# A change to a kernel

A Trainium2 kernel in raw Bass. Each change is traced through the code before it is run; then its result is given, and at the end why.

## The inputs

From the reference program:

~~~python
kernel_name = 'mk_gnn_resnorm_d1_gnn_r8_a45830'
_drawn_inputs = setup_inputs
def setup_inputs(seed: int=0):
    np.random.seed(seed)
    _w = jnp.asarray
    def _rec_inputs():
        import jax
        import jax.numpy as jnp
        _gk = jax.random.key(seed)
        x = -0.000202 + 1 * jax.random.normal(jax.random.fold_in(_gk, 1), (6250, 128), jnp.float32)
        src = jax.random.randint(jax.random.fold_in(_gk, 2), (200000,), 0, 6250, jnp.int32)
        dst = jax.random.randint(jax.random.fold_in(_gk, 3), (200000,), 0, 6250, jnp.int32)
        _o = jnp.argsort(dst, stable=True)
        src = src[_o]
        dst = dst[_o]
        edge_type_3 = jax.random.randint(jax.random.fold_in(_gk, 12), (200000,), 0, 3, jnp.int32)
        return (x, src, dst, edge_type_3)
    x, src, dst, edge_type_3 = _rec_inputs()
    def _L0_gnn_setup():
        import jax, jax.numpy as jnp
        import numpy as np
        N_NODES = 6250
        N_EDGES = 37500
        INPUT_DIM = 128
        HIDDEN_DIM = 256
        NUM_HEADS = 8
        HEAD_DIM = HIDDEN_DIM // NUM_HEADS
        NUM_EDGE_TYPES = 3
        key = jax.random.key(seed)
        ks = jax.random.split(key, 12)
        s_in = 1.0 / np.sqrt(INPUT_DIM)
        s_hid = 1.0 / np.sqrt(HIDDEN_DIM)
        return {'node_features': jax.random.normal(ks[0], (N_NODES, INPUT_DIM), jnp.float32), 'edges': jax.random.randint(ks[1], (N_EDGES, 2), 0, N_NODES), 'edge_types': jax.random.randint(ks[2], (N_EDGES,), 0, NUM_EDGE_TYPES), 'Wq': jax.random.normal(ks[3], (HIDDEN_DIM, INPUT_DIM), jnp.float32) * s_in, 'bq': jax.random.normal(ks[4], (HIDDEN_DIM,), jnp.float32) * s_in, 'Wk': jax.random.normal(ks[5], (HIDDEN_DIM, INPUT_DIM), jnp.float32) * s_in, 'bk': jax.random.normal(ks[6], (HIDDEN_DIM,), jnp.float32) * s_in, 'Wv': jax.random.normal(ks[7], (HIDDEN_DIM, INPUT_DIM), jnp.float32) * s_in, 'bv': jax.random.normal(ks[8], (HIDDEN_DIM,), jnp.float32) * s_in, 'edge_emb': jax.random.normal(ks[9], (NUM_EDGE_TYPES, HIDDEN_DIM), jnp.float32), 'Wo': jax.random.normal(ks[10], (INPUT_DIM, HIDDEN_DIM), jnp.float32) * s_hid, 'bo': jax.random.normal(ks[11], (INPUT_DIM,), jnp.float32) * s_hid}
    _L0_gnn_all = _L0_gnn_setup()
    _L0_gnn_in = {k: v for k, v in _L0_gnn_all.items() if k in ('Wq', 'bq', 'Wk', 'bk', 'Wv', 'bv', 'edge_emb', 'Wo', 'bo')}
    del _L0_gnn_all
    return {'x': x, 'src': src, 'dst': dst, 'edge_type_3': edge_type_3, 'L0_gnn_Wq': _L0_gnn_in['Wq'], 'L0_gnn_bq': _L0_gnn_in['bq'], 'L0_gnn_Wk': _L0_gnn_in['Wk'], 'L0_gnn_bk': _L0_gnn_in['bk'], 'L0_gnn_Wv': _L0_gnn_in['Wv'], 'L0_gnn_bv': _L0_gnn_in['bv'], 'L0_gnn_edge_emb': _L0_gnn_in['edge_emb'], 'L0_gnn_Wo': _L0_gnn_in['Wo'], 'L0_gnn_bo': _L0_gnn_in['bo']}
def setup_inputs(seed=0):
    import zlib
    import numpy as np
    out = dict(_drawn_inputs(seed))
    spreads = {}
    factors = {'L0_gnn_bq': 5.462, 'L0_gnn_bk': 5.102}
    for name, (base, spread) in spreads.items():
        noise = np.random.default_rng([zlib.crc32(name.encode()), seed]).standard_normal(out[name].shape)
        drawn = base * np.exp(spread * noise) if base else spread * noise
        out[name] = jnp.asarray(drawn.astype(out[name].dtype))
    for name, factor in factors.items():
        out[name] = (out[name] * factor).astype(out[name].dtype)
    return out
~~~

## The kernel

This version passes the check below. Parts that the changes do not touch are left out, as marked.

~~~python
import numpy as np
import concourse.bass as bass
from concourse import mybir
from contextlib import ExitStack
FP32 = mybir.dt.float32
BF16 = mybir.dt.bfloat16
I32 = mybir.dt.int32
U32 = mybir.dt.uint32
ALU = mybir.AluOpType
ACT = mybir.ActivationFunctionType
AX = mybir.AxisListType
P = 128
N = 6250
E = 200000
D = 128
HD = 256
H = 8
DH = HD // H
# ... lines 19 to 22 left out
SCALE = 1.0 / float(np.sqrt(np.float32(DH)))
GT = 8
# ... lines 25 to 27 left out
HI = NT + 1
PADKEY = NT * P + P - 1
KCOLS = KINDS * NT
SLOTS = 8
BLOCKS = (E + (SLOTS - 1) * N) // SLOTS
NS = -(-BLOCKS // P)
TPS = SLOTS
SUP = P * SLOTS
BT = 4
RB = 8
BPT = 4
TROWS = N + P
def build(nc, x, src, dst, kind, wq, bq, wk, bk, wv, bv, emb, wo, bo, out):
    with ExitStack() as ctx:
        def sb(name, shape, dt=FP32, c=ctx):
            return c.enter_context(nc.sbuf_tensor(name, shape, dt))
        def sem(name):
            return ctx.enter_context(nc.semaphore(name))
# ... lines 46 to 48 left out
        rec = nc.dram_tensor("rec", [NS * SUP, 2], I32).ap()
        sums = nc.dram_tensor("sums", [TROWS, HD], FP32).ap()
        ident = sb("ident", [P, P])
        below = sb("below", [P, P])
        above = sb("above", [P, P])
        iota_row_i = sb("iota_row_i", [P, KCOLS], I32)
        iota_row = sb("iota_row", [P, KCOLS], BF16)
        part_i = sb("part_i", [P, 1], I32)
# ... lines 57 to 59 left out
        own = sb("own", [P, BPT])
        trash = sb("trash", [P, 1])
        wot = sb("wot", [P, 2, D])
        perm = sb("perm", [P, P])
# ... lines 64 to 72 left out
        DCH = sem("DCH")
        pass_sp, pass_pool, pass_pe = sem("pass_sp"), sem("pass_pool"), sem("pass_pe")
        with ExitStack() as c0:
# ... lines 76 to 86 left out
            pw = c0.enter_context(nc.psum_tensor("pw", [P, 1024], FP32))
            px = c0.enter_context(nc.psum_tensor("px", [P, 2, 512], FP32))
            pq = c0.enter_context(nc.psum_tensor("pq", [P, 2, 2, 512], FP32))
            HALF = 3 * HD // 2
# ... lines 91 to 197 left out
                def link(ins):
                    chain[0] += 1
                    ins.then_inc(DCH, 1)
                    dve.wait_ge(DCH, chain[0])
# ... lines 202 to 237 left out
        with ExitStack() as c1:
# ... lines 239 to 253 left out
            pt = c1.enter_context(nc.psum_tensor("pt", [P, 2, 512], FP32))
            hist = c1.enter_context(nc.psum_tensor("hist", [P, 512], FP32))
# ... lines 256 to 272 left out
            def _(pe):
# ... lines 274 to 284 left out
                def count(g, par):
                    pe.wait_ge(onehots, g + 1)
                    for k in range(GT):
                        last = pe.matmul(hist[:, 0:KCOLS], oh_lo[:, par, k, :], oh_kh[:, par, k, :],
# ... lines 289 to 296 left out
            def _(dve):
                chain = [0]
                def link(ins):
                    chain[0] += 1
                    ins.then_inc(DCH, 1)
                    dve.wait_ge(DCH, chain[0])
# ... lines 303 to 329 left out
                def onehot(g, par, first):
# ... lines 331 to 335 left out
                    for k in range(GT):
                        dve.tensor_scalar(oh_lo[:, par, k, :], iota_row[:, 0:P], win[:, par, 0, k:k + 1], None, ALU.is_equal)
                        last = dve.tensor_scalar(oh_kh[:, par, k, :], iota_row[:, :], win[:, par, 1, k:k + 1], None, ALU.is_equal)
# ... lines 339 to 362 left out
        with ExitStack() as c2:
# ... lines 364 to 385 left out
            block = c2.enter_context(nc.Block())
            @block.sync
            def _(sp):
                def load(g, par, first):
                    if not first:
                        sp.wait_ge(krow_read, g - 1)
                        sp.sem_inc(pass_sp, 1)
                    sp.dma_start(krow[:, par, :], key_rows[bass.ds(g * GT, GT), :].rearrange("t e -> (t e)")
                                 .unsqueeze(0).to_broadcast([P, GT * P])).then_inc(krow_in[par], 16)
# ... lines 395 to 447 left out
            def _(dve):
                chain = [0]
                def link(ins):
                    chain[0] += 1
                    ins.then_inc(DCH, 1)
                    dve.wait_ge(DCH, chain[0])
                def step(g, par, do_oh, do_sel, gs=None, early=False):
                    q = 1 - par
                    if do_oh:
                        for n, a in enumerate((key_c, dst_c, lo_c, hi_c)):
                            last = dve.tensor_copy(win2[:, par, n, :], a[:, bass.ds(g * GT, GT)])
                        link(last)
                        dve.wait_ge(krow_in[par], 16 * (g // 2 + 1) if isinstance(g, int) else 8 * (g - par) + 16)
                        link(dve.tensor_scalar(lrow[:, :], krow[:, par, :], P - 1, None, ALU.bitwise_and))
                    for k in range(GT):
                        if do_oh:
                            dve.tensor_scalar(oh_e[:, par, k, :], iota_row[:, 0:P], win2[:, par, 2, k:k + 1], None, ALU.is_equal)
                            dve.tensor_scalar(oh_h[:, par, k, :], iota_row[:, 0:HI], win2[:, par, 3, k:k + 1], None, ALU.is_equal)
                            last = dve.tensor_scalar(oh_t[:, par, k, :], lrow[:, k * P:(k + 1) * P], part_f[:, 0:1], None, ALU.is_equal)
                            if k == GT - 1:
                                last.then_inc(ohs, 1)
                            last = dve.scalar_tensor_tensor(junk[:, k, :], krow[:, par, k * P:(k + 1) * P], win2[:, par, 0, k:k + 1],
                                                            below[:, :], ALU.is_equal, ALU.mult, accum_out=within[:, par, k:k + 1])
                            if k == GT - 1:
                                last.then_inc(krow_read, 1)
                        if do_sel:
                            dve.wait_ge(looked, gs * GT + k + 1)
                            last = dve.scalar_tensor_tensor(junk_s[:, k, :], iota_row[:, 0:HI], win2[:, q, 3, k:k + 1],
                                                            look[:, k % 4, 0:HI], ALU.is_equal, ALU.mult,
                                                            accum_out=base[:, q, k:k + 1])
                            last.then_inc(selected, 1)
                    if do_sel:
                        dve.wait_ge(selected, gs * GT + GT)
                        link(dve.tensor_tensor(sl[:, :], base[:, q, :], within[:, q, :], ALU.add))
                        if not early:
                            dve.wait_ge(scattered[q], (GT * 16) * (gs // 2) if isinstance(gs, int) else (GT * 8) * (gs - q))
                        link(dve.tensor_copy(sli[:, 0, :], sl[:, :]))
                        link(dve.tensor_scalar(sli[:, 1, :], sli[:, 0, :], 31, 3, ALU.bitwise_and, ALU.logical_shift_left))
                        link(dve.tensor_scalar(sli[:, 2, :], sli[:, 0, :], 5, 7, ALU.logical_shift_right, ALU.bitwise_and))
                        link(dve.tensor_scalar(sli[:, 3, :], sli[:, 0, :], 8, 8, ALU.logical_shift_right, ALU.logical_shift_left))
# ... lines 488 to 490 left out
                        link(dve.tensor_tensor(place[:, q, :], sli[:, 1, :], sli[:, 3, :], ALU.bitwise_or))
                        dve.tensor_copy(junk_p[:, :], sl[:, 0:1]).then_inc(placed, 1)
                    dve.sem_clear(DCH)
                    chain[0] = 0
                step(0, 0, True, False)
                step(1, 1, True, True, 0, True)
                step(2, 0, True, True, 1, True)
                step(3, 1, True, True, 2)
                with dve.Fori(2, GROUPS // 2) as i:
                    for par in range(2):
                        step(2 * i + par, par, True, True, 2 * i + par - 1)
                step(GROUPS, 0, False, True, GROUPS - 1)
        with ExitStack() as c3:
            slot_rec = sb("slot_rec", [P, 4, TPS, 2], I32, c3)
            blk_src = sb("blk_src", [P, 4, 1], I32, c3)
            src_f = sb("src_f", [P, 2, 1], FP32, c3)
            qg = sb("qg", [P, 2, HD], FP32, c3)
            qt = sb("qt", [P, TPS, H * BPT], FP32, c3)
            qd = sb("qd", [P, 2, TPS, 4, H * BPT], FP32, c3)
# ... lines 510 to 520 stand in the diff
            mt = sb("mt", [P, 2, HD], FP32, c3)
            same = sb("same", [P, 4, P], FP32, c3)
            src_b = sb("src_b", [P, 1], FP32, c3)
            early_n = sb("early_n", [P, 1], FP32, c3)
            keep = sb("keep", [P, 2], FP32, c3)
            junk3 = sb("junk3", [P, P], FP32, c3)
            row_f = sb("row_f", [P, 1], FP32, c3)
            row_i = sb("row_i", [P, 4, 1], I32, c3)
# ... lines 529 to 536 stand in the diff
            added, kv_clear, late_clear = sem("added"), sem("kv_clear"), sem("late_clear")
            q_turned, q_spread, k_turned, scored = sem("q_turned"), sem("q_spread"), sem("k_turned"), sem("scored")
# ... lines 539 to 553 stand in the diff
                return n * (s // ring + 1) if isinstance(s, int) else n // ring * (s - k) + n
            @block.sync
            def _(sp):
                def load(s, k):
                    if not has(s, 0):
                        return
                    if has(s, 4):
                        sp.wait_ge(k_turned, 2 * s - 6)
                        sp.sem_inc(pass_sp, 1)
                    sp.dma_start(slot_rec[:, k, :, :].rearrange("p j f -> p (j f)"),
                                 rec[bass.ds(s * SUP, SUP), :].rearrange("(p j) f -> p (j f)", p=P)).then_inc(rec_in[k], 16)
                    view = rec[bass.ds(s * SUP, SUP), 1].rearrange("(q b o j) -> q b o j", q=4, b=BPT, o=SLOTS)[:, :, 0, :]
                    with nc.allow_non_contiguous_dma(reason="one source a block"):
# ... lines 567 to 577 stand in the diff
                    par = k % 2
                    if has(s, 0):
                        gp.wait_ge(rec_in[k], uses(s, k, 4, 80))
                        gp.sem_inc(pass_pool, 1)
                        if has(s, 2):
                            gp.wait_ge(q_turned, s - 1)
                            gp.sem_inc(pass_pool, 1)
                        gp.indirect_dma_start(out=qg[:, par, :], out_offset=None, in_=q_tab,
                                              in_offset=bass.IndirectOffsetOnAxis(ap=blk_src[:, k, :].bitcast(U32), axis=0),
                                              bounds_check=N - 1, oob_is_err=False).then_inc(q_in[par], 16)
                        for b in range(2):
                            r = 2 * k + b
                            if has(s, 4):
                                gp.wait_ge(valued, 2 * s + b - 7)
                                gp.sem_inc(pass_pool, 1)
                            for i in range(BT):
                                gp.indirect_dma_start(out=kv[:, r, i, :], out_offset=None, in_=kv_tab,
                                                      in_offset=bass.IndirectOffsetOnAxis(
                                                          ap=slot_rec[:, k, BT * b + i, 0:1].bitcast(U32), axis=0),
                                                      bounds_check=N - 1, oob_is_err=False).then_inc(kv_in[r], 16)
                    if has(s, ADD_LAG):
                        d = s - ADD_LAG
                        gp.wait_ge(summed_copied, d + 1)
                        gp.sem_inc(pass_pool, 1)
                        if has(d, 1):
                            gp.wait_ge(added, 16 * d)
                            gp.sem_inc(pass_pool, 1)
                        gp.indirect_dma_start(out=sums, out_offset=bass.IndirectOffsetOnAxis(
                                                  ap=row_i[:, (k - ADD_LAG) % 4, :].bitcast(U32), axis=0),
                                              in_=summed[:, (k - ADD_LAG) % 2, :], in_offset=None, bounds_check=TROWS - 1,
                                              oob_is_err=True, compute_op=ALU.add).then_inc(added, 16)
                gp.wait_ge(kv_clear, 1)
                gp.sem_inc(pass_pool, 1)
                for s in range(2):
                    body(s, s)
# ... lines 613 to 632 stand in the diff
                    for half in range(2):
                        act.wait_ge(weighed, 2 * n + half + 1)
                        t = slice(2 * half, 2 * half + 2)
                        for q in range(4):
                            r = slice(32 * q, 32 * q + 32)
                            last = act.activation(ad[r, b, 2 * H * half:2 * H * (half + 1), q, :],
                                                  at[r, b, t, :, :].rearrange("p i g c -> p (i g) c"), ACT.Copy)
                        last.then_inc(spread, 1)
# ... lines 641 to 672 stand in the diff
                    n = 2 * s + b
                    if b == 0:
# ... lines 675 to 681 stand in the diff
                    last.then_inc(scored, 1)
                def values(s, k, b):
                    n = 2 * s + b
                    if b == 0 and has(s, 2):
                        pe.wait_ge(m_turned, s - 1)
                    for half in range(2):
                        pe.wait_ge(spread, 2 * n + half + 1)
                        pe.sem_inc(pass_pe, 1)
                        for g in range(H):
                            for i in range(2 * half, 2 * half + 2):
                                last = pe.matmul(po[32 * i:32 * i + 32, k % 2, P * b:P * b + P],
                                                 kv[:, 2 * k + b, i, HD + g * DH:HD + (g + 1) * DH],
# ... lines 694 to 724 stand in the diff
                def tick(ins):
                    chain[0] += 1
                    ins.then_inc(DCH, 1)
                    return chain[0]
                def link(ins):
                    dve.wait_ge(DCH, tick(ins))
# ... lines 731 to 737 stand in the diff
                    dve.wait_ge(kv_in[r], uses(s, k, 4, 64))
# ... lines 739 to 857 stand in the diff
            sq = kv[:, :, :, :].rearrange("p a b c -> p (a b c)")[:, 0:NT * D].rearrange("p (t d) -> p t d", d=D)
            ms = sb("ms", [P, RING, HD], FP32, c4)
            mst = sb("mst", [P, 2, HD], FP32, c4)
            stat = sb("stat", [P, 3, NT], FP32, c4)
            pt4 = c4.enter_context(nc.psum_tensor("pt4", [P, 2, 512], FP32))
            py4 = c4.enter_context(nc.psum_tensor("py4", [P, 2, 512], FP32))
            x_all, steps, squared, rooted, y_out = sem("x_all"), sem("steps"), sem("squared"), sem("rooted"), sem("y_out")
            centred, cleared, varied = sem("centred"), sem("cleared"), sem("varied")
            ms_in = [sem(f"ms_in{i}") for i in range(RING)]
            ms_turned, mst_copied, out_done, x_added = sem("ms_turned"), sem("mst_copied"), sem("out_done"), sem("x_added")
            block = c4.enter_context(nc.Block())
            @block.sync
            def _(sp):
                def load(t, r):
                    sp.dma_start(ms[:, r, :], sums[bass.ds(t * P, P), :]).then_inc(ms_in[r], 16)
                for r in range(RING):
                    load(r, r)
                sp.wait_ge(cleared, 1)
                sp.dma_start(xs[:, 0:NT - 1, :], x[0:(NT - 1) * P, :].rearrange("(t p) d -> p t d", p=P)).then_inc(x_all, 16)
                sp.dma_start(xs[0:TAIL, NT - 1, :], x[(NT - 1) * P:N, :]).then_inc(x_all, 16)
                with sp.Fori(1, NT // RING) as i:
                    for r in range(RING):
                        sp.wait_ge(ms_turned, RING * i + r - 3)
                        sp.sem_inc(pass_sp, 1)
                        load(RING * i + r, r)
                sp.wait_ge(ms_turned, NT - RING)
                load(NT - 1, 0)
                sp.wait_ge(steps, 1)
                sp.dma_start(out[0:(NT - 1) * P, :].rearrange("(t p) d -> p t d", p=P), xs[:, 0:NT - 1, :]).then_inc(y_out, 16)
                sp.dma_start(out[(NT - 1) * P:N, :], xs[0:TAIL, NT - 1, :]).then_inc(y_out, 16)
                sp.wait_ge(y_out, 32)
            @block.tensor
            def _(pe):
                def tile(t, r, uses_r, first):
                    k = r % 2
                    pe.wait_ge(ms_in[r], 16 * uses_r)
                    for c in range(2):
                        last = pe.transpose(pt4[:, k, c * P:(c + 1) * P], ms[:, r, c * P:(c + 1) * P], ident[:, :])
                    last.then_inc(ms_turned, 1)
# ... lines 897 to 899 left out
                    for c in range(2):
                        last = pe.matmul(py4[:, k, 0:D], mst[:, k, c * P:(c + 1) * P], wot[:, c, :], start=(c == 0), stop=(c == 1))
                    last.then_inc(out_done, 1)
# ... lines 903 to 909 left out
            def _(act):
                def tile(t, k, first):
# ... lines 912 to 914 left out
                    act.activation(mst[:, k, :], pt4[:, k, 0:HD], ACT.Copy).then_inc(mst_copied, 1)
# ... lines 916 to 926 left out
            def _(dve):
                chain = [0]
                def link(ins):
                    chain[0] += 1
                    ins.then_inc(DCH, 1)
                    dve.wait_ge(DCH, chain[0])
# ... lines 933 to 936 left out
                for k in range(KINDS):
                    for t in range(NT):
                        last = dve.scalar_tensor_tensor(xs[:, t, :], kindw[:, k, :], counts[:, k, t:t + 1], xs[:, t, :], ALU.mult, ALU.add)
                    link(last)
                def add(t, k):
# ... lines 942 to 975 left out
~~~

## The check

Each version is built for the chip and then run in the instruction-level simulator with its race detector on. The run must end, and the outputs must be finite and agree with the reference within bounds. A version can fail by a data race, a semaphore race, a deadlock, NaN or inf, wrong values, a read of memory that it has not written, or a refusal by the build. The simulator fills memory that was never written with NaN and refuses most reads of bytes that still belong to an earlier tile. The race detector takes semaphore waits and drains, with what follows from them, as order. Queue order serves between TensorE's matmuls and transposes, except in the row-tile case below; on another engine it does not order a compute instruction's write after an earlier compute instruction's read, whatever the distance. It also counts as data races, when nothing orders them, two engines on one PSUM bank and 32-partition quadrant, reads included; two matmuls from different row tiles of one tiling mode into one bank and quadrant; and two Pool instructions in which different Q7 cores both read or both write the same 16 partitions, the cores being counted from each operand's start partition. A wait on an engine's compute instruction covers its earlier compute instructions. Most reads of SBUF or PSUM bytes last written under another tensor's name are refused, padding included.

## Change 1, to the kernel above

~~~diff
--- before.py
+++ after.py
@@ -510,11 +510,16 @@
             valid = sb("valid", [P, TPS], FP32, c3)
             mask = sb("mask", [P, 2, TPS, BPT], FP32, c3)
             kt = sb("kt", [P, 2, BT * HD], FP32, c3)
-            sc = sb("sc", [P, BT * HD], FP32, c3)
-            se = sb("se", [P, BT, H, H], FP32, c3)
-            ex = sb("ex", [P, BT, H, H], FP32, c3)
-            mx = sb("mx", [P, BT, H], FP32, c3)
-            den = sb("den", [P, BT, H], FP32, c3)
+            group_i = sb("group_i", [P, 2], I32, c3)
+            group_f = sb("group_f", [P, 2], FP32, c3)
+            take = sb("take", [P, BPT], FP32, c3)
+            take_s = sb("take_s", [P, BPT, SLOTS], FP32, c3)
+            gather_h = sb("gather_h", [P, BT, P], FP32, c3)
+            own_sc = sb("own_sc", [P, 2, BT * HD], FP32, c3)
+            se = sb("se", [P, 2, H, BT * H], FP32, c3)
+            ex = sb("ex", [P, 2, H, BT * H], FP32, c3)
+            mx = sb("mx", [P, BT * H], FP32, c3)
+            den = sb("den", [P, BT * H], FP32, c3)
             rm = sb("rm", [P, BT, H, BPT], FP32, c3)
             at = sb("at", [P, 2, BT, H, H * BPT], FP32, c3)
             ad = sb("ad", [P, 2, BT * H, 4, H * BPT], FP32, c3)
@@ -529,8 +534,10 @@
             summed = sb("summed", [P, 2, HD], FP32, c3)
             ps = c3.enter_context(nc.psum_tensor("ps", [P, 2, BT * HD], FP32))
             po = c3.enter_context(nc.psum_tensor("po", [P, 2, 512], FP32))
-            prow = c3.enter_context(nc.psum_tensor("prow", [P, 512], FP32))
-            psum_b = c3.enter_context(nc.psum_tensor("psum_b", [P, 512], FP32))
+            pt = c3.enter_context(nc.psum_tensor("pgat", [P, 512], FP32))
+            pmix = c3.enter_context(nc.psum_tensor("pmix", [P, 512], FP32))
+            psum_b = pmix[:, 0:HD]
+            prow, pcol = pmix[:, HD:HD + P], pmix[:, HD + P:HD + P + 1]
             rec_in = [sem(f"rec_in{i}") for i in range(4)]
             q_in = [sem("q_in0"), sem("q_in1")]
             kv_in = [sem(f"kv_in{i}") for i in range(RB)]
@@ -539,15 +546,12 @@
             shifted, exped, weighed, spread, valued = sem("shifted"), sem("exped"), sem("weighed"), sem("spread"), sem("valued")
             src_floated, src_rowed, same_built = sem("src_floated"), sem("src_rowed"), sem("same_built")
             m_turned, blocks_summed, summed_copied = sem("m_turned"), sem("blocks_summed"), sem("summed_copied")
+            picked_act, picked_dve, gathered, t_turned = sem("picked_act"), sem("picked_dve"), sem("gathered"), sem("t_turned")
             ADD_LAG = 6
             block = c3.enter_context(nc.Block())
-            def supertiles(body, first, last, peel=4):
-                for s in range(first, peel):
-                    body(s, s % 4)
-                return peel // 4, (NS - 1) // 4
-            def rest(body, last):
-                for s in range((NS - 1) // 4 * 4, last):
-                    body(s, s % 4)
+            PEEL = 8
+            LOOPS = (PEEL // 4, (NS - 2) // 4)
+            TAIL_S = LOOPS[1] * 4
             def has(s, lag):
                 return not isinstance(s, int) or 0 <= s - lag < NS
             def uses(s, k, ring, n):
@@ -567,11 +571,13 @@
                         for q in range(4):
                             sp.dma_start(blk_src[32 * q:32 * q + 32, k, :],
                                          view[q].rearrange("b j -> j b").unsqueeze(2)).then_inc(rec_in[k], 16)
-                lo, hi = supertiles(load, 0, NS)
-                with sp.Fori(lo, hi) as i:
+                for s in range(PEEL):
+                    load(s, s % 4)
+                with sp.Fori(*LOOPS) as i:
                     for k in range(4):
                         load(4 * i + k, k)
-                rest(load, NS)
+                for s in range(TAIL_S, NS):
+                    load(s, s % 4)
             @block.gpsimd
             def _(gp):
                 def body(s, k):
@@ -613,20 +619,32 @@
                 gp.memset(kv[:, 4:, :, :].rearrange("p a b c -> p (a b c)"), 0.0).then_inc(late_clear, 1)
                 gp.wait_ge(late_clear, 1)
                 gp.sem_inc(pass_pool, 1)
-                lo, hi = supertiles(body, 2, NS + ADD_LAG, 8)
-                with gp.Fori(lo, hi) as i:
+                for s in range(2, PEEL):
+                    body(s, s % 4)
+                with gp.Fori(*LOOPS) as i:
                     for k in range(4):
                         body(4 * i + k, k)
-                rest(body, NS + ADD_LAG)
+                for s in range(TAIL_S, NS + ADD_LAG):
+                    body(s, s % 4)
                 gp.wait_ge(added, 16 * NS)
             @block.scalar
             def _(act):
-                def exp(n):
+                def pick(s, b):
+                    n = 2 * s + b
+                    act.wait_ge(scored, n + 2)
+                    if not isinstance(n, int) or n >= 1:
+                        act.wait_ge(gathered, n)
+                    for block in range(BPT):
+                        to, at_ps = (a[:, 1 - b, 0:2 * HD].rearrange("p (m b o) -> p m b o", b=BPT, o=SLOTS)[:, :, block, :]
+                                     for a in (own_sc, ps))
+                        last = act.activation(to, at_ps, ACT.Copy, scale=take[:, block:block + 1])
+                    last.then_inc(picked_act, 1)
+                def exp(n, b):
                     act.wait_ge(shifted, n + 1)
-                    if not isinstance(n, int) or n >= 1:
-                        act.wait_ge(weighed, 2 * n)
-                    act.activation(ex[:, :, :, :].rearrange("p a g h -> p (a g h)"),
-                                   se[:, :, :, :].rearrange("p a g h -> p (a g h)"), ACT.Exp, scale=SCALE).then_inc(exped, 1)
+                    if not isinstance(n, int) or n >= 2:
+                        act.wait_ge(weighed, 2 * n - 2)
+                    act.activation(ex[:, b, :, :].rearrange("p g c -> p (g c)"),
+                                   se[:, b, :, :].rearrange("p g c -> p (g c)"), ACT.Exp, scale=SCALE).then_inc(exped, 1)
                 def spread_at(n, b):
                     if not isinstance(n, int) or n >= 2:
                         act.wait_ge(valued, n - 1)
@@ -641,32 +659,33 @@
                 act.wait_ge(kv_clear, 2)
                 def body(s, k):
                     par = k % 2
+                    if has(s, 0):
+                        pick(s, 0)
                     if has(s, 1):
                         spread_at(2 * s - 2, 0)
+                    if has(s, 0):
+                        exp(2 * s, 0)
                     if has(s, -1):
-                        act.wait_ge(q_turned, s + 2)
-                        if has(s, 1):
-                            act.wait_ge(scored, 2 * s)
+                        pick(s, 1)
+                    if has(s, -2):
+                        act.wait_ge(q_turned, s + 3)
+                        if has(s, 0):
+                            act.wait_ge(scored, 2 * s + 2)
                         for q in range(4):
                             r = slice(32 * q, 32 * q + 32)
-                            last = act.activation(qd[r, 1 - par, :, q, :], qt[r, :, :], ACT.Copy)
+                            last = act.activation(qd[r, par, :, q, :], qt[r, :, :], ACT.Copy)
                         last.then_inc(q_spread, 1)
-                    if has(s, 3):
-                        act.wait_ge(blocks_summed, s - 2)
-                        if has(s, 5):
-                            act.wait_ge(added, 16 * (s - 4))
-                        act.activation(summed[:, 1 - par, :], psum_b[:, 0:HD], ACT.Copy).then_inc(summed_copied, 1)
-                    if has(s, 0):
-                        exp(2 * s)
                     if has(s, 1):
                         spread_at(2 * s - 1, 1)
                     if has(s, 0):
-                        exp(2 * s + 1)
-                lo, hi = supertiles(body, -1, NS + 3, 8)
-                with act.Fori(lo, hi) as i:
+                        exp(2 * s + 1, 1)
+                for s in range(-2, PEEL):
+                    body(s, s % 4)
+                with act.Fori(*LOOPS) as i:
                     for k in range(4):
                         body(4 * i + k, k)
-                rest(body, NS + 3)
+                for s in range(TAIL_S, NS + 1):
+                    body(s, s % 4)
             @block.tensor
             def _(pe):
                 def scores(s, par, b):
@@ -675,7 +694,8 @@
                         pe.wait_ge(q_spread, s + 1)
                     pe.wait_ge(k_turned, n + 1)
                     if not isinstance(n, int) or n >= 2:
-                        pe.wait_ge(shifted, n - 1)
+                        pe.wait_ge(picked_act, n - 1)
+                        pe.wait_ge(picked_dve, n - 1)
                     for i in range(BT):
                         last = pe.matmul(ps[:, b, i * HD:(i + 1) * HD], qd[:, par, BT * b + i, :, :].rearrange("p q c -> p (q c)"),
                                          kt[:, b, i * HD:(i + 1) * HD], start=True, stop=True)
@@ -694,31 +714,48 @@
                                                  ad[:, b, H * i + g, :, :].rearrange("p q c -> p (q c)"),
                                                  start=(g == 0), stop=(g == H - 1), tile_position=(0, 32 * i))
                     last.then_inc(valued, 1)
+                def gather(n, b):
+                    pe.wait_ge(picked_act, n + 1)
+                    pe.wait_ge(picked_dve, n + 1)
+                    if not isinstance(n, int) or n >= 1:
+                        pe.wait_ge(t_turned, n)
+                    for i in range(BT):
+                        last = pe.matmul(pt[:, 0:HD], gather_h[:, i, :], own_sc[:, b, i * HD:(i + 1) * HD],
+                                         start=(i == 0), stop=(i == BT - 1))
+                    last.then_inc(gathered, 1)
                 def body(s, k):
                     par = k % 2
                     if has(s, 0):
                         scores(s, par, 0)
-                    if has(s, 3):
-                        pe.wait_ge(m_turned, s - 2)
-                        if has(s, 4):
-                            pe.wait_ge(summed_copied, s - 3)
-                        pe.matmul(psum_b[:, 0:HD], same[:, (k - 3) % 4, :], mt[:, 1 - par, :], start=True, stop=True).then_inc(blocks_summed, 1)
+                    if has(s, 4):
+                        pe.wait_ge(m_turned, s - 3)
+                    if has(s, 5):
+                        pe.wait_ge(summed_copied, s - 4)
+                    if has(s, 2):
+                        pe.wait_ge(same_built, s - 1)
+                    if has(s, 4):
+                        pe.matmul(psum_b, same[:, k, :], mt[:, par, :], start=True, stop=True).then_inc(blocks_summed, 1)
+                    if has(s, 1):
+                        pe.wait_ge(src_floated, s)
+                        pe.matmul(prow, src_f[:, 1 - par, :].to_broadcast([P, P]), perm[:, :], start=True, stop=True)
+                        pe.matmul(pcol, perm[:, :], src_f[:, 1 - par, :], start=True, stop=True).then_inc(src_rowed, 1)
+                    if has(s, 2):
+                        values(s - 2, (k - 2) % 4, 0)
+                    if has(s, 1):
+                        gather(2 * s - 1, 1)
+                    if has(s, 0):
+                        scores(s, par, 1)
                     if has(s, 2):
                         values(s - 2, (k - 2) % 4, 1)
                     if has(s, 0):
-                        scores(s, par, 1)
-                        pe.wait_ge(src_floated, s + 1)
-                        if has(s, 1):
-                            pe.wait_ge(same_built, s)
-                        pe.matmul(prow[:, 0:P], src_f[:, par, :].to_broadcast([P, P]), perm[:, :], start=True, stop=True)
-                        pe.matmul(prow[:, P:P + 1], perm[:, :], src_f[:, par, :], start=True, stop=True).then_inc(src_rowed, 1)
-                    if has(s, 1):
-                        values(s - 1, (k - 1) % 4, 0)
-                lo, hi = supertiles(body, 0, NS + 3)
-                with pe.Fori(lo, hi) as i:
+                        gather(2 * s, 0)
+                for s in range(PEEL):
+                    body(s, s % 4)
+                with pe.Fori(*LOOPS) as i:
                     for k in range(4):
                         body(4 * i + k, k)
-                rest(body, NS + 3)
+                for s in range(TAIL_S, NS + 4):
+                    body(s, s % 4)
             @block.vector
             def _(dve):
                 chain = [0]
@@ -731,7 +768,19 @@
                 dve.memset(qg[:, :, :], 0.0)
                 dve.memset(kv[:, 0:4, :, :].rearrange("p a b c -> p (a b c)"), 0.0).then_inc(kv_clear, 1)
                 dve.memset(qd[:, :, :, :, :].rearrange("p a j q c -> p (a j q c)"), 0.0)
+                dve.tensor_scalar(group_i[:, 0:1], part_i[:, :], 2, None, ALU.logical_shift_right)
+                link(dve.tensor_scalar(group_i[:, 1:2], part_i[:, :], BPT - 1, None, ALU.bitwise_and))
+                link(dve.tensor_copy(group_f[:, :], group_i[:, :]))
+                dve.tensor_scalar(take[:, :], iota_row[:, 0:BPT], group_f[:, 1:2], None, ALU.is_equal)
+                link(dve.memset(gather_h[:, :, :].rearrange("p i c -> p (i c)"), 0.0))
+                for i in range(BT):
+                    last = dve.tensor_scalar(gather_h[:, i, :].rearrange("p (q i h) -> p q i h", q=4, i=BT)[:, :, i, :],
+                                             iota_row[:, 0:4 * H].rearrange("p (q h) -> p q h", q=4), group_f[:, 0:1], None, ALU.is_equal)
+                link(last)
+                dve.tensor_copy(take_s[:, :, :], take[:, :].unsqueeze(2).to_broadcast([P, BPT, SLOTS]))
                 dve.memset(ad[:, :, :, :, :].rearrange("p a j q c -> p (a j q c)"), 0.0).then_inc(kv_clear, 1)
+                dve.sem_clear(DCH)
+                chain[0] = 0
                 def turn_k(s, k, b):
                     r = 2 * k + b
                     n = 2 * s + b
@@ -739,119 +788,124 @@
                     if not isinstance(n, int) or n >= 2:
                         dve.wait_ge(scored, n - 1)
                     dve.transpose(kt[:, b, :].rearrange("p (i c) -> p i c", i=BT), kv[:, r, :, 0:HD]).then_inc(k_turned, 1)
-                def select_and_weigh(s, par, b):
+                def turn_q(s, par):
+                    dve.wait_ge(q_in[par], uses(s, par, 2, 16))
+                    if has(s, 1):
+                        dve.wait_ge(q_spread, s)
+                    dve.transpose(qt[:, :, :].rearrange("p j (h b) -> p h j b", h=H),
+                                  qg[:, par, :].rearrange("p (h j b) -> p h j b", h=H, j=TPS)).then_inc(q_turned, 1)
+                def period(s, k, b):
+                    par = k % 2
                     n = 2 * s + b
-                    new = has(s, 0)
+                    now = has(s, 0)
                     old = has(s, 1) if b == 0 else has(s, 0)
-                    old_par = par if b == 1 else 1 - par
-                    v = sc[:, :].rearrange("p (m b) -> p m b", b=BPT)
-                    f = se[:, :, :, :].rearrange("p a g h -> p (a g h)")
-                    def select(k):
-                        if k == 0:
-                            return tick(dve.tensor_scalar(f, v[:, :, 0], own[:, 0:1], None, ALU.mult))
-                        return tick(dve.scalar_tensor_tensor(f, v[:, :, k], own[:, k:k + 1], f, ALU.mult, ALU.add))
+                    new = has(s, 0) if b == 0 else has(s, -1)
+                    w_par = par if b == 1 else 1 - par
+                    ahead = (k + 1) % 4
                     def attention(i):
                         return dve.tensor_tensor(at[:, 1 - b, i, :, :].rearrange("p g (h b) -> p g h b", h=H),
-                                                 ex[:, i, :, :].unsqueeze(3).to_broadcast([P, H, H, BPT]),
+                                                 ex[:, 1 - b, :, H * i:H * i + H].unsqueeze(3).to_broadcast([P, H, H, BPT]),
                                                  rm[:, i, :, :].unsqueeze(1).to_broadcast([P, H, H, BPT]), ALU.mult)
+                    if b == 1 and has(s, -2):
+                        turn_q(s + 2, par)
+                    if now:
+                        dve.wait_ge(gathered, n + 1)
+                        dve.transpose(se[:, b, :, :].rearrange("p g c -> p (g c)"), pt[:, 0:HD]).then_inc(t_turned, 1)
                     if new:
-                        dve.wait_ge(scored, n + 1)
-                        turned = tick(dve.transpose(sc[:, :], ps[:, b, :]))
+                        dve.wait_ge(scored, n + 2)
+                        to, at_ps = (a[:, 1 - b, 2 * HD:].rearrange("p (m c) -> p m c", c=BPT * SLOTS) for a in (own_sc, ps))
+                        dve.tensor_tensor(to, at_ps, take_s[:, :, :].rearrange("p b o -> p (b o)").unsqueeze(1)
+                                          .to_broadcast([P, 2 * H, BPT * SLOTS]), ALU.mult).then_inc(picked_dve, 1)
+                    if now:
+                        dve.wait_ge(t_turned, n + 1)
+                        most = tick(dve.tensor_reduce(mx[:, :], se[:, b, :, :].rearrange("p g c -> p c g"), AX.X, ALU.max))
                     if old:
                         dve.wait_ge(exped, n)
-                        summed_up = tick(dve.tensor_reduce(den[:, :, :], ex[:, :, :, :].rearrange("p a g h -> p a h g"), AX.X, ALU.add))
-                    if new:
-                        dve.wait_ge(DCH, turned)
-                        chosen = select(0)
+                        summed_up = tick(dve.tensor_reduce(den[:, :], ex[:, 1 - b, :, :].rearrange("p g c -> p c g"), AX.X, ALU.add))
+                    if now:
+                        dve.wait_ge(DCH, most)
+                        dve.tensor_tensor(se[:, b, :, :], se[:, b, :, :], mx[:, :].unsqueeze(1).to_broadcast([P, H, BT * H]),
+                                          ALU.subtract).then_inc(shifted, 1)
                     if old:
                         dve.wait_ge(DCH, summed_up)
-                        inverted = tick(dve.reciprocal(den[:, :, :], den[:, :, :]))
-                    if new:
-                        dve.wait_ge(DCH, chosen)
-                        chosen = select(1)
+                        inverted = tick(dve.reciprocal(den[:, :], den[:, :]))
+                    if b == 0 and has(s, -1):
+                        if has(s, 1):
+                            dve.wait_ge(src_rowed, s)
+                        dve.tensor_copy(src_f[:, 1 - par, :], blk_src[:, ahead, :]).then_inc(src_floated, 1)
+                        valid_set = tick(dve.tensor_scalar(valid[:, :], slot_rec[:, ahead, :, 0], float(N), None, ALU.is_lt))
+                    if b == 1 and now:
+                        dve.wait_ge(src_rowed, s + 1)
+                        if has(s, 4):
+                            dve.wait_ge(blocks_summed, s - 3)
+                        column = tick(dve.tensor_copy(src_b[:, :], pcol))
                     if old:
                         dve.wait_ge(DCH, inverted)
-                        weights = tick(dve.tensor_tensor(rm[:, :, :, :], den[:, :, :].unsqueeze(3).to_broadcast([P, BT, H, BPT]),
-                                                         mask[:, old_par, BT * (1 - b):BT * (1 - b) + BT, :].unsqueeze(2)
+                        weights = tick(dve.tensor_tensor(rm[:, :, :, :],
+                                                         den[:, :].rearrange("p (i h) -> p i h", h=H).unsqueeze(3).to_broadcast([P, BT, H, BPT]),
+                                                         mask[:, w_par, BT * (1 - b):BT * (1 - b) + BT, :].unsqueeze(2)
                                                          .to_broadcast([P, BT, H, BPT]), ALU.mult))
-                    if new:
-                        dve.wait_ge(DCH, chosen)
-                        chosen = select(2)
+                    if b == 0 and has(s, -1):
+                        turn_k(s + 1, ahead, 1)
+                    if b == 1 and has(s, -2):
+                        turn_k(s + 2, (k + 2) % 4, 0)
+                    if b == 1 and now:
+                        dve.wait_ge(DCH, column)
+                        dve.tensor_scalar(same[:, k, :], prow, src_b[:, :], None, ALU.is_equal)
+                        dve.tensor_scalar(keep[:, 1:2], src_b[:, :], float(N), None, ALU.is_lt)
+                        dve.tensor_tensor(row_f[:, :], src_b[:, :], trash[:, :], ALU.subtract)
+                        earlier = tick(dve.scalar_tensor_tensor(junk3[:, :], prow, src_b[:, :], below[:, :], ALU.is_equal,
+                                                                ALU.mult, accum_out=early_n[:, :]))
                     if old:
                         dve.wait_ge(DCH, weights)
                         if not isinstance(n, int) or n >= 3:
                             dve.wait_ge(spread, 2 * n - 4)
                         attention(0)
-                    if new:
-                        dve.wait_ge(DCH, chosen)
-                        chosen = select(3)
-                    if old:
-                        attention(1).then_inc(weighed, 1)
-                    if new:
-                        dve.wait_ge(DCH, chosen)
-                        most = tick(dve.tensor_reduce(mx[:, :, :], se[:, :, :, :].rearrange("p a g h -> p a h g"), AX.X, ALU.max))
-                    if old:
-                        attention(2)
-                    if new:
-                        dve.wait_ge(DCH, most)
-                        dve.tensor_tensor(se[:, :, :, :], se[:, :, :, :], mx[:, :, :].unsqueeze(2).to_broadcast([P, BT, H, H]),
-                                          ALU.subtract).then_inc(shifted, 1)
-                    if old:
-                        attention(3).then_inc(weighed, 1)
-                def build_same(s, k):
-                    dve.wait_ge(src_rowed, s + 1)
-                    if has(s, 4):
-                        dve.wait_ge(blocks_summed, s - 3)
-                    link(dve.tensor_copy(src_b[:, :], prow[:, P:P + 1]))
-                    dve.tensor_scalar(same[:, k, :], prow[:, 0:P], src_b[:, :], None, ALU.is_equal)
-                    dve.tensor_scalar(keep[:, 1:2], src_b[:, :], float(N), None, ALU.is_lt)
-                    dve.tensor_tensor(row_f[:, :], src_b[:, :], trash[:, :], ALU.subtract)
-                    link(dve.scalar_tensor_tensor(junk3[:, :], prow[:, 0:P], src_b[:, :], below[:, :], ALU.is_equal,
-                                                  ALU.mult, accum_out=early_n[:, :]))
-                    link(dve.scalar_tensor_tensor(keep[:, 0:1], early_n[:, :], 0.0, keep[:, 1:2], ALU.is_equal, ALU.mult))
-                    link(dve.scalar_tensor_tensor(row_f[:, :], row_f[:, :], keep[:, 0:1], trash[:, :], ALU.mult, ALU.add))
-                    if has(s, 4):
-                        dve.wait_ge(added, 16 * (s - 3))
-                    dve.tensor_copy(row_i[:, k, :], row_f[:, :]).then_inc(same_built, 1)
-                def body(s, k):
-                    par = k % 2
-                    ahead = (k + 1) % 4
-                    if has(s, -1):
-                        dve.wait_ge(q_in[1 - par], uses(s + 1, 1 - par, 2, 16))
-                        if has(s, 0):
-                            dve.wait_ge(q_spread, s + 1)
-                        dve.transpose(qt[:, :, :].rearrange("p j (h b) -> p h j b", h=H),
-                                      qg[:, 1 - par, :].rearrange("p (h j b) -> p h j b", h=H, j=TPS)).then_inc(q_turned, 1)
-                        if has(s, 1):
-                            dve.wait_ge(src_rowed, s)
-                        dve.tensor_copy(src_f[:, 1 - par, :], blk_src[:, ahead, :]).then_inc(src_floated, 1)
-                        valid_set = tick(dve.tensor_scalar(valid[:, :], slot_rec[:, ahead, :, 0], float(N), None, ALU.is_lt))
-                    select_and_weigh(s, par, 0)
-                    if has(s, -1):
+                    if b == 0 and has(s, -1):
                         dve.wait_ge(DCH, valid_set)
                         tick(dve.tensor_tensor(mask[:, 1 - par, :, :], valid[:, :].unsqueeze(2).to_broadcast([P, TPS, BPT]),
                                                own[:, :].unsqueeze(1).to_broadcast([P, TPS, BPT]), ALU.mult))
-                        turn_k(s + 1, ahead, 0)
-                    if has(s, 2):
+                    if b == 1 and now:
+                        dve.wait_ge(DCH, earlier)
+                        kept = tick(dve.scalar_tensor_tensor(keep[:, 0:1], early_n[:, :], 0.0, keep[:, 1:2], ALU.is_equal, ALU.mult))
+                    if old:
+                        attention(1).then_inc(weighed, 1)
+                    if b == 1 and now:
+                        dve.wait_ge(DCH, kept)
+                        row = tick(dve.scalar_tensor_tensor(row_f[:, :], row_f[:, :], keep[:, 0:1], trash[:, :], ALU.mult, ALU.add))
+                    if old:
+                        attention(2)
+                        attention(3).then_inc(weighed, 1)
+                    if b == 1 and now:
+                        dve.wait_ge(DCH, row)
+                        if has(s, 4):
+                            dve.wait_ge(added, 16 * (s - 3))
+                        dve.tensor_copy(row_i[:, k, :], row_f[:, :]).then_inc(same_built, 1)
+                    if b == 0 and has(s, 2):
                         dve.wait_ge(valued, 2 * s - 2)
                         if has(s, 4):
                             dve.wait_ge(blocks_summed, s - 3)
                         dve.transpose(mt[:, par, :], po[:, par, 0:HD].rearrange("p (r h b) -> p h r b", r=TPS, h=H))\
                            .then_inc(m_turned, 1)
-                    select_and_weigh(s, par, 1)
-                    if has(s, -1):
-                        turn_k(s + 1, ahead, 1)
-                    if has(s, 0):
-                        build_same(s, k)
+                    if b == 1 and has(s, 3):
+                        dve.wait_ge(blocks_summed, s - 2)
+                        if has(s, 5):
+                            dve.wait_ge(added, 16 * (s - 4))
+                        dve.tensor_copy(summed[:, 1 - par, :], psum_b).then_inc(summed_copied, 1)
+                def body(s, k):
+                    period(s, k, 0)
+                    period(s, k, 1)
                     if chain[0]:
                         dve.wait_ge(DCH, chain[0])
-                    dve.sem_clear(DCH)
-                    chain[0] = 0
-                lo, hi = supertiles(body, -1, NS + 2)
-                with dve.Fori(lo, hi) as i:
+                        dve.sem_clear(DCH)
+                        chain[0] = 0
+                for s in range(-2, PEEL):
+                    body(s, s % 4)
+                with dve.Fori(*LOOPS) as i:
                     for k in range(4):
                         body(4 * i + k, k)
-                rest(body, NS + 2)
+                for s in range(TAIL_S, NS + 3):
+                    body(s, s % 4)
         with ExitStack() as c4:
             RING = 4
             xs = sb("xs", [P, NT, D], FP32, c4)
~~~

### Trace

1. The diff in order.
 - Tiles: `sc` goes; `group_i`, `group_f`, `take`, `take_s`, `gather_h`, `own_sc` come; `se`, `ex` become double and laid out [g, (i h)]; `mx`, `den` are reshaped.
 - PSUM: `prow` and `psum_b` share one tensor `pmix`; `pt` ("pgat") is new.
 - Semaphores: `picked_act`, `picked_dve`, `gathered`, `t_turned`. Loop helpers become `PEEL`, `LOOPS`, `TAIL_S`.
 - SP and Pool: loop bounds only.
 - ACT: `pick` added, `exp` per buffer, `qd` one supertile earlier, the `summed` copy removed.
 - PE: `scores` waits on picks; `gather` added; body reordered and `psum_b` one supertile later.
 - DVE: setup of the masks; `select_and_weigh`, `build_same` and the body merged into `period`.

2. Space and bounds. PSUM: `ps` 4 banks, `po` 2, `pt` 1, `pmix` 1, so 8. `pmix` uses 256+128+1 of 512 columns. SBUF grows by about 8 KiB a partition (`own_sc` 8 for `sc` 4, `gather_h` 2, one more each for `se` and `ex`); the whole total cannot be formed. BLOCKS = 243750//8 = 30468, NS = 239, LOOPS = (2, 59), TAIL_S = 236. Looped s is 8..235, and the furthest reaches, s+2 = 237 and s-7 = 1, lie inside 0..238, so `has` returning True is right.

3. Do the values survive? Row 32q+4h+b of `ps`, column 32(8i+g)+c, holds slot c, head h, if c//8 equals b. `take` is p&3 against the block, and c splits as (b o), so both pick halves keep those columns. `gather_h[p,i,32q+8i+h]` is one where 8q+h equals p>>2. Hence `pt[32q+8i+h, 32g+c]` is the score, and the 32x32 transpose gives `se[32q+c, g, 8i+h]`. `mx` and `den` reduce over g; `ex[:, 1 - b, :, H*i:H*i+H]` and `den` viewed "(i h)" agree. The gather is a plain selection, four fp32 matmuls with `start=(i == 0)`.

4. Who writes the new tiles first? `group_i` is linked, `group_f` linked, `gather_h` memset linked before its ones, `take` covered by the same links. `take_s` is followed by the memset that brings `kv_clear` to 2, which ACT awaits before reading `take`. PE reads `gather_h` after `picked_dve`, a later DVE increment. `own_sc` columns 0:512 come from ACT's four blocks, 512:1024 from DVE. `dve.sem_clear(DCH)` follows a link that waited for every tick. `part_i`'s own writer is in left-out lines.

5. Do the two pickers collide in `ps`? Each buffer is 1024 fp32, two banks. ACT reads 0:512, DVE reads 512:1024: different banks. PE writes buffer b for n only after `picked_act` and `picked_dve` reach n-1, meaning picks 0..n-2. Period n makes pick n+1, and the first is at n = -1, so the counts match. The Trainium skill's PSUM page makes any same bank and quadrant overlap of two engines a collision; none is left here.

6. `own_sc` reuse. ACT writes pick n+1 after `gathered` n, i.e. gather n-1, the last user of that buffer. DVE writes it after `gathered` n+1. `pt`: gather n waits `t_turned` n, transpose n-1. Closed.

7. Can PE write `pmix` while DVE reads it? PE body s+1 waits `summed_copied` s-3 (d to s-4) and `same_built` s (to s-1), then writes `psum_b` for d = s-3 and `prow`, `pcol` for s. DVE period (s,1) waits `src_rowed` s+1, after both writes, then reads `pcol`, `prow`, and last `psum_b`. Body s+2 waits `same_built` s+1 and `summed_copied` s-2, the ends of those reads. At s+1 = 4, `psum_b` starts with `same_built` 3. In the tail, body 240 waits `same_built` 239 and has no `prow`; 241 and 242 wait the copies but not `same_built`. Each `start=True` group is one matmul, so clearing the bank's bits spoils no partial sum.

8. `same`, `mt`, `summed`, `row_i`. PE reads `same[:, k]`, `mt[:, par]` for s-4; DVE rewrites both after `blocks_summed` s-3. `summed[:, 1 - par]` holds s-3 and waits `added` for s-5. `row_i` waits adds through s-4. Pool's `summed_copied` d+1 now comes from DVE after `row_i` of d.

9. Same-engine DVE hazards, where queue order gives nothing.
 - `se[:, b]`: period n-1 waited `exped` n-1, so exp n-2 and its subtract ended; reduce waits `t_turned` n+1, subtract waits `most`.
 - `mx`: the subtract of n-1 is followed by a tick that is waited (`inverted`; at n-1 = 0, `valid_set`).
 - `rm`: `inverted` is issued after the earlier attentions. `den`: `weights` was waited.
 - `mask[:, 1 - par]` is read by `weights` and rewritten after `wait_ge(DCH, weights)`.
 - `row_f`: the `row_i` copy is covered by the next body's waited ticks before the new subtract.
 - The clear waits for the last tick; period 239 clears, and 240 and 241 make none.

10. `ex` and `at`: exp n waits `weighed` 2n-2, attention of n-2; attention of n-1 waits `spread` 2n-4, copies of n-3. `qd[:, par]` for s+2 waits `scored` 2s+2, both halves of s. `slot_rec`: DVE reads `ahead` before `turn_k(s + 1, ahead, 1)`, whose increment frees the slot. `turn_q` of that supertile had already waited `q_in`, so the records had landed.

11. Does it deadlock? Start: DVE body -2 runs `turn_q(0)` and `turn_k(0,0,0)`; ACT body -2 spreads; DVE -1 turns the second half; PE scores 0 lets both picks run, then scores 1 and gather 0 release period (0,0). Steady state: period (s,0) needs the end of PE body s, which needs pick 2s (ACT body s-1, period (s-1,1)), `t_turned` 2s and spread of 2s-3 (ACT body s-1, weighed in period (s-1,0)). ACT pick(s,1) needs scores(s+1,0), which needs `q_spread` s+2 from ACT body s-1 and `k_turned` 2s+3 from period (s-1,1). None points forward.

12. Does the longer reach starve Pool? Period (s,1) needs kv of s+2, over s-2's slot; values(s-2) end in PE body s, already required. The same Pool body adds s-4 after `summed_copied` s-3, from period (s-1,1). End: ACT to 239, DVE to 241, PE to 242, Pool to 244 produce the last spread, copy, block sum and add. No cycle.

13. Legality: each new DVE op has at most one PSUM input, starts at partition 0; matmul outputs are at most 256 columns in one bank; ACT Copy takes a per-partition scale. The riskiest new access is the shared `pmix` bank, closed by PE's `same_built` and `summed_copied` waits before each rewrite. The forecast is a pass; the unseen space total and builder details remain the doubt.

Verdict before the run: it passes the check (chance of passing: 83 in 100).

### Result

The version passed the check.

## Why change 1 passed

A near version failed with a data race:

~~~text
PsumBankConflict: PSUM bank conflict (core 0): Activation READ(ps) and the earlier DVE READ(ps) both use PSUM bank 0, partitions 0-31, and nothing orders them: the earlier instruction is DVE instruction #14498 and engine Activation is only synchronized with DVE instructions through #14491.
[cut]
~~~

From that version to this one (the hunks that bear on the fault; 4 others are left out):

~~~diff
--- before.py
+++ after.py
@@ -514,4 +514,5 @@
             group_f = sb("group_f", [P, 2], FP32, c3)
             take = sb("take", [P, BPT], FP32, c3)
+            take_s = sb("take_s", [P, BPT, SLOTS], FP32, c3)
             gather_h = sb("gather_h", [P, BT, P], FP32, c3)
             own_sc = sb("own_sc", [P, 2, BT * HD], FP32, c3)
@@ -552,8 +553,4 @@
             LOOPS = (PEEL // 4, (NS - 2) // 4)
             TAIL_S = LOOPS[1] * 4
-            def pick(eng_op, b, block):
-                def view(a):
-                    return a[:, b, :].rearrange("p (m b o) -> p m b o", b=BPT, o=SLOTS)[:, :, block, :]
-                return eng_op(view(own_sc), view(ps), take[:, block:block + 1])
             def has(s, lag):
                 return not isinstance(s, int) or 0 <= s - lag < NS
@@ -633,11 +630,13 @@
             @block.scalar
             def _(act):
-                def pick_two(s, b):
+                def pick(s, b):
                     n = 2 * s + b
                     act.wait_ge(scored, n + 2)
                     if not isinstance(n, int) or n >= 1:
                         act.wait_ge(gathered, n)
-                    for block in range(2):
-                        last = pick(lambda o, i, t: act.activation(o, i, ACT.Copy, scale=t), 1 - b, block)
+                    for block in range(BPT):
+                        to, at_ps = (a[:, 1 - b, 0:2 * HD].rearrange("p (m b o) -> p m b o", b=BPT, o=SLOTS)[:, :, block, :]
+                                     for a in (own_sc, ps))
+                        last = act.activation(to, at_ps, ACT.Copy, scale=take[:, block:block + 1])
                     last.then_inc(picked_act, 1)
                 def exp(n, b):
@@ -779,4 +778,5 @@
                                              iota_row[:, 0:4 * H].rearrange("p (q h) -> p q h", q=4), group_f[:, 0:1], None, ALU.is_equal)
                 link(last)
+                dve.tensor_copy(take_s[:, :, :], take[:, :].unsqueeze(2).to_broadcast([P, BPT, SLOTS]))
                 dve.memset(ad[:, :, :, :, :].rearrange("p a j q c -> p (a j q c)"), 0.0).then_inc(kv_clear, 1)
                 dve.sem_clear(DCH)
@@ -814,7 +814,7 @@
                     if new:
                         dve.wait_ge(scored, n + 2)
-                        for block in range(2, BPT):
-                            last = pick(lambda o, i, t: dve.tensor_scalar(o, i, t, None, ALU.mult), 1 - b, block)
-                        last.then_inc(picked_dve, 1)
+                        to, at_ps = (a[:, 1 - b, 2 * HD:].rearrange("p (m c) -> p m c", c=BPT * SLOTS) for a in (own_sc, ps))
+                        dve.tensor_tensor(to, at_ps, take_s[:, :, :].rearrange("p b o -> p (b o)").unsqueeze(1)
+                                          .to_broadcast([P, 2 * H, BPT * SLOTS]), ALU.mult).then_inc(picked_dve, 1)
                     if now:
                         dve.wait_ge(t_turned, n + 1)
~~~

The place most likely to break was the concurrent reading of `ps` by two engines. ACT and DVE both wait for `scored` at `n + 2` and then pick from the same buffer, with no wait between them.

One buffer is `BT * HD` = 1024 fp32 columns, 4096 bytes, which is two 2 KiB banks. ACT now takes `a[:, 1 - b, 0:2 * HD]`, columns 0 to 511, and DVE takes `a[:, 1 - b, 2 * HD:]`, columns 512 to 1023. Each engine thus has a bank to itself.

In the near version the view `"p (m b o) -> p m b o"` ran over all 1024 columns. ACT read blocks 0 and 1, DVE blocks 2 and 3, so both strode through both banks on disjoint columns. The message reports that pair: Activation READ(ps) and DVE READ(ps), bank 0, partitions 0-31, unordered.

The deciding rule stands in the check's text (one bank and quadrant, reads included), and the Trainium skill's PSUM page measures the same collision on trn2 even at disjoint columns. DVE now picks all four blocks of its bank in one `tensor_tensor`, and that instruction takes the per-column mask `take_s`.

PE's rewrite of the buffer is held by `pe.wait_ge(picked_act, n - 1)` and `pe.wait_ge(picked_dve, n - 1)`.

The trace in hindsight. The forecast was right. Step 5 decided it: it set ACT on columns 0:512 and DVE on 512:1024, in different banks, which is the point where the near version failed. Step 4 left `part_i`'s writer to left-out lines. It also gave the ordering of `take` for ACT, but not of `take_s` for DVE's own read; that is covered because `scored` depends on `k_turned`, incremented by a DVE instruction later than the `take_s` copy. Step 13 called the shared `pmix` bank the riskiest; step 7's waits do close it, but the near run shows the `ps` split to be the one that had failed. The pass settles the SBUF total and the builder doubts left in steps 2 and 13.

To carry over. When ScalarE and VectorE share the reading of one PSUM buffer with no wait between them, work out which 2 KiB banks each strided view reaches: a split by interleaved columns shares banks, a split at a bank boundary does not.
